# A change to a kernel

A Trainium2 kernel in Tile. Each change is traced through the code before it is run; then its result is given, and at the end why.

## The kernel

This version passes the check below. Parts that the changes do not touch are left out, as marked.

~~~python
import math
from contextlib import ExitStack
import concourse.bass as bass
import concourse.tile as tile
from concourse import mybir
from concourse.masks import make_identity
from concourse._compat import with_exitstack
F32 = mybir.dt.float32
BF16 = mybir.dt.bfloat16
FP8 = mybir.dt.float8e5
I32 = mybir.dt.int32
AF = mybir.ActivationFunctionType
ALU = mybir.AluOpType
P = 128
EPS = 1e-5
NEG = -(2.0**53)
NEG8 = -57344.0
ALPHA = 0.2
@with_exitstack
def general_path(
    ctx: ExitStack,
    tc: tile.TileContext,
# ... lines 23 to 39 left out
):
    nc = tc.nc
    B, N, D = x.shape
    DFF = W1.shape[1]
    H, HD = 8, D // 8
    SLOT = 64
    NT = N // P
    NPAIR = H // 2
    DC = D // P
    FC = DFF // P
    QW = 512
    NQH = N // QW
    TPH = QW // P
    SCALE = 1.0 / math.sqrt(HD)
    const = ctx.enter_context(tc.tile_pool(name="const", bufs=1))
    xp = ctx.enter_context(tc.tile_pool(name="xp", bufs=2))
    adjp = ctx.enter_context(tc.tile_pool(name="adjp", bufs=2))
    mqp = ctx.enter_context(tc.tile_pool(name="mqp", bufs=NT + 2))
    mkp = ctx.enter_context(tc.tile_pool(name="mkp", bufs=NT))
    bigp = ctx.enter_context(tc.tile_pool(name="bigp", bufs=3))
    midp = ctx.enter_context(tc.tile_pool(name="midp", bufs=5))
    rowp = ctx.enter_context(tc.tile_pool(name="rowp", bufs=5))
    tmpp = ctx.enter_context(tc.tile_pool(name="tmpp", bufs=2))
    smallp = ctx.enter_context(tc.tile_pool(name="smallp", bufs=3))
    psc = ctx.enter_context(tc.tile_pool(name="psc", bufs=3, space=bass.MemoryType.PSUM))
    psm = ctx.enter_context(tc.tile_pool(name="psm", bufs=2, space=bass.MemoryType.PSUM))
    def sc_tile(name):
        return psc.tile([P, 2, QW], F32, tag="sc", name=name)
    def ps_tile(shape, name, dtype=F32):
        return psm.tile(shape, dtype, tag="ps", name=name)
    def load_x():
        xt = xp.tile([P, NT, D], F32, tag="x", name=f"x_{b}")
        nc.sync.dma_start(xt, x[bass.ds(bi, 1)].rearrange("o (t p) d -> p (o t) d", p=P))
        return xt
    def load_mask(t):
        a = adjp.tile([P, N], I32, tag="adj", name=f"adj_{b}_{t}")
        nc.sync.dma_start(a, adj[bass.ds(bi, 1), t * P : (t + 1) * P, :].rearrange("o p k -> p (o k)"))
        m = mqp.tile([P, N], BF16, tag="mq", name=f"mq_{b}_{t}")
        nc.vector.tensor_scalar(m, a, 0.0, NEG, op0=ALU.is_le, op1=ALU.mult)
        return m
    ident = const.tile([P, P], F32, name="ident")
    make_identity(nc, ident)
    identb = const.tile([P, P], BF16, name="identb")
    nc.vector.tensor_copy(identb, ident)
    mhalf = const.tile([P, NT], F32, name="mhalf")
    nc.gpsimd.memset(mhalf, -0.5)
    def broadcast_row(src, name):
        t = const.tile([P, D], F32, name=name)
        nc.scalar.dma_start(t, bass.AP(tensor=src.tensor, offset=src.offset, ap=[[0, P], [1, D]]))
        return t
    def columns(src, n, name):
        t = const.tile([P, n], F32, name=name)
        nc.scalar.dma_start(t, bass.AP(tensor=src.tensor, offset=src.offset, ap=[[1, P], [P, n]]))
        return t
    def weight(src, name):
        k, n = src.shape
        t = const.tile([P, k // P, n], F32, name=name)
        nc.scalar.dma_start(t, src.rearrange("(c p) n -> p c n", p=P))
        return t
    g1 = broadcast_row(gamma1, "g1")
    be1 = broadcast_row(beta1, "be1")
    b2r = broadcast_row(b2, "b2r")
# ... lines 102 to 112 left out
    def norm_stats(src, nt, name):
        st = smallp.tile([P, nt, nc.vector.BN_STATS_DIM], F32, tag="st", name=f"st_{name}")
        mv = smallp.tile([P, nt, nc.vector.BN_AGGR_DIM], F32, tag="mv", name=f"mv_{name}")
        for t in range(nt):
            nc.vector.bn_stats(st[:, t, :], src[:, t, :])
            nc.vector.bn_aggr(mv[:, t, :], st[:, t, :])
        ve = smallp.tile([P, nt], F32, tag="ve", name=f"ve_{name}")
        nc.vector.tensor_scalar_add(ve, mv[:, :, 1], EPS)
        rs = smallp.tile([P, nt], F32, tag="rs", name=f"rs_{name}")
        nc.gpsimd.tensor_tensor(rs, ve, mhalf[:, :nt], op=ALU.pow)
        return mv, rs
    def normalize(dst, src, mv, rs, t):
        nc.vector.tensor_scalar(
            dst, src, mv[:, t, 0:1], rs[:, t : t + 1], op0=ALU.subtract, op1=ALU.mult
        )
    b = 0
    with tc.For_i(0, B, 1) as bi:
        xt = load_x()
        mq = [load_mask(t) for t in range(NT)]
        mv, rs = norm_stats(xt, NT, f"a{b}")
        h = midp.tile([P, NT, D], F32, tag="mid", name=f"h_{b}")
# ... lines 134 to 136 left out
        va = bigp.tile([P, NT, H, SLOT], F32, tag="big", name=f"va_{b}")
        nc.gpsimd.memset(va[:, :, :, HD:], 0.0)
        nc.gpsimd.memset(va[:, :, :, HD : HD + 1], 1.0)
        mv, rs = norm_stats(h, NT, f"b{b}")
        kT = bigp.tile([P, NPAIR, N], F32, tag="big", name=f"kT_{b}")
        for t in range(NT):
            nrm = tmpp.tile([P, D], F32, tag="w1", bufs=4, name=f"nrm_{b}_{t}")
# ... lines 144 to 156 left out
        qT = bigp.tile([P, NPAIR, N], F32, tag="big", name=f"qT_{b}")
        for t in range(NT):
            mx = smallp.tile([P, H], F32, tag="mx", name=f"mx_{b}_{t}")
# ... lines 160 to 183 left out
            bad = smallp.tile([P, H], F32, tag="bad", name=f"bad_{b}_{t}")
            nc.vector.tensor_scalar(bad, mx, 1.0e23, 0.0, op0=ALU.mult, op1=ALU.mult)
            qa = tmpp.tile([P, H, SLOT], F32, tag="w2", name=f"qa_{b}_{t}")
# ... lines 187 to 195 left out
        for kt in range(NT):
# ... lines 197 to 199 left out
            m = mkp.tile([P, N], BF16, tag="mk", name=f"mk_{b}_{kt}")
            nc.scalar.copy(m, pt.rearrange("p t q -> p (t q)"))
            mk.append(m)
        def scores(pr, qh, kt):
# ... lines 204 to 216 left out
            e = rowp.tile([P, 2, QW], F32, tag="row", name=f"e_{b}_{pr}_{qh}_{kt}")
# ... lines 218 to 220 left out
        def weigh(pr, qh, kt, e):
# ... lines 222 to 234 left out
            os = tmpp.tile([P, QW], F32, tag="w2", name=f"os_{b}_{pr}_{qh}")
# ... lines 236 to 241 left out
            rl = smallp.tile([P, TPH, 2], F32, tag="rl", name=f"rl_{b}_{pr}_{qh}")
            nc.vector.reciprocal(rl, pt[:, :, :, HD])
            ot = tmpp.tile([P, TPH, 2, HD], F32, tag="w1", bufs=4, name=f"ot_{b}_{pr}_{qh}")
# ... lines 245 to 250 left out
        before = None
# ... lines 252 to 257 left out
        mv, rs = norm_stats(h, NT, f"c{b}")
        for qh in range(NQH):
            y = rowp.tile([P, TPH, D], F32, tag="row", name=f"y_{b}_{qh}")
            yT = midp.tile([P, DC, QW], F32, tag="mid", name=f"yT_{b}_{qh}")
# ... lines 262 to 278 left out
            hid = bigp.tile([P, FC, QW], F32, tag="big", name=f"hid_{b}_{qh}")
# ... lines 280 to 305 left out
        mv, rs = norm_stats(xt, NT, f"d{b}")
        fT = midp.tile([P, DC, N], F32, tag="mid", name=f"fT_{b}")
        for qh in range(NQH):
            ft = rowp.tile([P, TPH, D], F32, tag="row", name=f"ft_{b}_{qh}")
# ... lines 310 to 318 left out
        hT = midp.tile([P, DC, N], F32, tag="mid", name=f"hT_{b}")
        tT = midp.tile([P, DC, N], F32, tag="mid", name=f"tT_{b}")
        def project(dst, wt, src, name, bias=None):
            for oc in range(DC):
                pp = sc_tile(f"{name}_{b}_{oc}")
                for dc in range(DC):
                    for qh in range(NQH):
                        nc.tensor.matmul(
                            pp[:, qh, :],
                            wt[:, dc, oc * P : (oc + 1) * P],
                            src[:, dc, qh * QW : (qh + 1) * QW],
                            start=(dc == 0),
                            stop=(dc == DC - 1),
                        )
                pf = pp.rearrange("p c q -> p (c q)")
                if bias is None:
                    nc.scalar.copy(dst[:, oc, :], pf)
                else:
                    nc.vector.tensor_scalar_add(dst[:, oc, :], pf, bias[:, oc : oc + 1])
# ... lines 338 to 349 left out
        ay = smallp.tile([P, NT], F32, tag="ay", name=f"ay_{b}")
        nc.vector.tensor_copy(ay, pay)
        gw = midp.tile([P, NT, D], F32, tag="mid", name=f"gw_{b}")
        for t0 in range(0, NT, 2):
# ... lines 354 to 364 left out
        def logits(t):
# ... lines 366 to 375 left out
            e = rowp.tile([P, N], F32, tag="row", name=f"e1_{b}_{t}")
# ... lines 377 to 379 left out
            m1 = smallp.tile([P, 3], F32, tag="m1", name=f"m1_{b}_{t}")
# ... lines 381 to 388 left out
            l1 = smallp.tile([P, 2], F32, tag="l1", name=f"l1_{b}_{t}")
# ... lines 390 to 392 left out
        def attend(t, e, l1):
            pt = sc_tile(f"ptp_{b}_{t}").rearrange("p c (k q) -> p (c k) q", q=P)
            for kt in range(NT):
                nc.tensor.transpose(pt[:, kt, :], e[:, kt * P : (kt + 1) * P], ident)
            pT = rowp.tile([P, NT, P], F32, tag="row", name=f"pT_{b}_{t}")
            nc.scalar.copy(pT[:, : NT // 2], pt[:, : NT // 2])
            nc.vector.tensor_copy(pT[:, NT // 2 :], pt[:, NT // 2 :])
            pf = ps_tile([P, D], f"pf_{b}_{t}")
            for dc in range(DC):
                nc.tensor.matmul(
                    pf,
                    fT[:, dc, t * P : (t + 1) * P],
                    wo1[:, dc, :],
                    start=(dc == 0),
                    stop=(dc == DC - 1),
                )
            z = tmpp.tile([P, D], F32, tag="w1", bufs=4, name=f"z_{b}_{t}")
            nc.scalar.copy(z, pf)
            pa = ps_tile([P, D], f"pa_{b}_{t}")
            for kt in range(NT):
                nc.tensor.matmul(
                    pa, pT[:, kt, :], gw[:, kt, :], start=(kt == 0), stop=(kt == NT - 1)
                )
            nc.vector.scalar_tensor_tensor(z, pa, l1[:, 1:2], z, op0=ALU.mult, op1=ALU.add)
            en = tmpp.tile([P, D], F32, tag="w1", bufs=4, name=f"en_{b}_{t}")
            nc.vector.tensor_scalar_min(en, z, 0.0)
            nc.scalar.activation(en, en, AF.Exp)
            nc.vector.tensor_scalar_add(en, en, -1.0)
            nc.vector.scalar_tensor_tensor(z, z, 0.0, en, op0=ALU.max, op1=ALU.add)
            nc.gpsimd.tensor_add(z, z, xt[:, t, :])
            nc.sync.dma_start(out[bass.ds(bi, 1), t * P : (t + 1) * P, :].rearrange("o p d -> p (o d)"), z)
        before = None
# ... lines 425 to 451 left out
):
    nc = tc.nc
    B, N, D = x.shape
    DFF = W1.shape[1]
    H, HD = 8, D // 8
    GH = 4
    NG = H // GH
    NT = N // P
    DC = D // P
    FC = DFF // P
    QW = 512
    NQH = N // QW
    TPH = QW // P
    CW = 256
    NCH = N // CW
    TPC = CW // P
    SCALE = 1.0 / math.sqrt(HD)
    pool = lambda name, bufs, **kw: ctx.enter_context(tc.tile_pool(name=name, bufs=bufs, **kw))
# ... lines 470 to 480 left out
    tmpp = pool("tmpp", 2)
    smallp = pool("smallp", 3)
# ... lines 483 to 485 left out
    def ps_tile(shape, name, dtype=F32):
        return psm.tile(shape, dtype, tag="ps", name=name)
    def fetch_mask(b, t, tag):
        halves = []
        for c in range(0, N, QW):
            a = adjp.tile([P, QW], I32, tag=f"adj{tag}", name=f"adj_{tag}_{b}_{t}_{c}")
            nc.sync.dma_start(a, adj[b, t * P : (t + 1) * P, c : c + QW])
            halves.append(a)
        return b, t, tag, halves
    def convert_mask(b, t, tag, halves, absent):
        m = mqp.tile([P, N], BF16, tag=tag, name=f"{tag}_{b}_{t}")
        for i, a in enumerate(halves):
            nc.vector.tensor_scalar(
                m[:, i * QW : (i + 1) * QW], a, 0.0, absent, op0=ALU.is_le, op1=ALU.mult
            )
        return m
    ident = const.tile([P, P], F32, name="ident")
    make_identity(nc, ident)
    identb = const.tile([P, P], BF16, name="identb")
    nc.vector.tensor_copy(identb, ident)
    ones = const.tile([P, HD], F32, name="ones")
    nc.gpsimd.memset(ones, 1.0)
    minus1 = const.tile([P, 1], F32, name="minus1")
    nc.gpsimd.memset(minus1, -1.0)
    mhalf = const.tile([P, NT], F32, name="mhalf")
    nc.gpsimd.memset(mhalf, -0.5)
    def broadcast_row(src, name):
        t = const.tile([P, D], F32, name=name)
        nc.scalar.dma_start(t, bass.AP(tensor=src.tensor, offset=src.offset, ap=[[0, P], [1, D]]))
        return t
    def columns(src, n, name):
        t = const.tile([P, n], F32, name=name)
        nc.scalar.dma_start(t, bass.AP(tensor=src.tensor, offset=src.offset, ap=[[1, P], [P, n]]))
        return t
    def weight(src, name, pad=0):
        k, n = src.shape
        t = const.tile([P, k // P, n + pad], F32, name=name)
        nc.scalar.dma_start(t[:, :, :n], src.rearrange("(c p) n -> p c n", p=P))
        return t
    g1 = broadcast_row(gamma1, "g1")
    be1 = broadcast_row(beta1, "be1")
    b2r = broadcast_row(b2, "b2r")
# ... lines 528 to 536 left out
    wm = const.tile([P, DC, D], F32, name="wm")
    w_a1 = const.tile([P, DC], F32, name="w_a1")
    def staged(src, name):
        t = ep.tile([P, DC, D], F32, tag="e", name=name)
        nc.scalar.dma_start(t, src.rearrange("(c p) n -> p c n", p=P))
        return t
    def transposed(src, name):
        dst = ep.tile([P, DC, D], F32, tag="e", name=name)
        for oc in range(DC):
            pt = ps_tile([P, DC, P], f"p_{name}_{oc}")
            for ic in range(DC):
                nc.tensor.transpose(pt[:, ic, :], src[:, ic, oc * P : (oc + 1) * P], ident)
            nc.vector.tensor_copy(dst[:, oc, :], pt.rearrange("p c q -> p (c q)"))
        return dst
    def product(dst, lhs, rhs, n, name):
        for oc in range(DC):
            pp = ps_tile([P, n], f"p_{name}_{oc}")
            for kc in range(DC):
                nc.tensor.matmul(
                    pp,
                    lhs[:, kc, oc * P : (oc + 1) * P],
                    rhs[:, kc, :n],
                    start=(kc == 0),
                    stop=(kc == DC - 1),
                )
            nc.vector.tensor_copy(dst[:, oc, :], pp)
    wT = transposed(staged(W, "wl"), "wT")
    waT = transposed(staged(a_12, "wa"), "waT")
    wb = ep.tile([P, DC, D], F32, tag="e", name="wb")
# ... lines 566 to 568 left out
    product(wo2[:, :, D : D + 1], wT, a2c.unsqueeze(2), 1, "w_a2")
    nc.gpsimd.memset(wo2[:, :, D + 1 : D + 2], 0.0)
    def norm_stats(srcs, name):
        nt = len(srcs)
        st = smallp.tile([P, nt, nc.vector.BN_STATS_DIM], F32, tag="st", name=f"st_{name}")
        mv = smallp.tile([P, nt, nc.vector.BN_AGGR_DIM], F32, tag="mv", name=f"mv_{name}")
        for t in range(nt):
            nc.vector.bn_stats(st[:, t, :], srcs[t])
            nc.vector.bn_aggr(mv[:, t, :], st[:, t, :])
        ve = smallp.tile([P, nt], F32, tag="ve", name=f"ve_{name}")
        nc.vector.tensor_scalar_add(ve, mv[:, :, 1], EPS)
        rs = smallp.tile([P, nt], F32, tag="rs", name=f"rs_{name}")
        nc.gpsimd.tensor_tensor(rs, ve, mhalf[:, :nt], op=ALU.pow)
        return mv, rs
    def normalize(dst, src, mv, rs, t):
        nc.vector.tensor_scalar(
            dst, src, mv[:, t, 0:1], rs[:, t : t + 1], op0=ALU.subtract, op1=ALU.mult
        )
    hs = {}
    def prologue(b, st):
        h = hs[b] = hp.tile([P, NT, D], F32, tag="h", name=f"h_{b}")
        for t0 in range(0, NT, TPC):
            nc.sync.dma_start(
                h[:, t0 : t0 + TPC, :],
                x[b, t0 * P : (t0 + TPC) * P, :].rearrange("(t p) d -> p t d", p=P),
            )
        yield
        for t0 in range(0, NT, TPC):
            mv, rs = norm_stats([h[:, t0 + i, :] for i in range(TPC)], f"a{b}_{t0}")
            for i in range(TPC):
                t = t0 + i
                normalize(h[:, t, :], h[:, t, :], mv, rs, i)
                nc.scalar.activation(h[:, t, :], h[:, t, :], AF.Relu)
            yield
        va = st["va"] = vp.tile([P, NT, D], F32, tag="va", name=f"va_{b}")
        kT = st["kT"] = vp.tile([P, NG, N], F32, tag="kT", name=f"kT_{b}")
        for t0 in range(0, NT, TPC):
            mv, rs = norm_stats([h[:, t0 + i, :] for i in range(TPC)], f"b{b}_{t0}")
            for i in range(TPC):
                t = t0 + i
                nrm = tmpp.tile([P, D], F32, tag="w1", bufs=4, name=f"nrm_{b}_{t}")
                normalize(nrm, h[:, t, :], mv, rs, i)
                nc.gpsimd.tensor_mul(nrm, nrm, g1)
                nc.gpsimd.tensor_add(va[:, t, :], nrm, be1)
            yield
            for i in range(TPC):
                t = t0 + i
                pt = ps_tile([P, NG, P], f"ptk_{b}_{t}")
                for g in range(NG):
                    nc.tensor.transpose(pt[:, g, :], va[:, t, g * P : (g + 1) * P], ident)
                nc.scalar.copy(kT[:, :, t * P : (t + 1) * P], pt)
            yield
    def turn_masks(b, qh, st):
        m = st[qh] = mkp.tile([P, NT, QW], FP8, tag="mk", name=f"mk_{b}_{qh}")
        ts = list(range(qh * TPH, (qh + 1) * TPH))
        raw = fetch_mask(b, ts[0], "a")
        yield
        mq = convert_mask(*raw, NEG8)
        raw = fetch_mask(b, ts[1], "a")
        for i in range(TPH):
            yield
            pt = ps_tile([P, NT, P], f"ptm_{b}_{qh}_{i}", BF16)
            for kt in range(NT):
                nc.tensor.transpose(pt[:, kt, :], mq[:, kt * P : (kt + 1) * P], identb)
            nc.scalar.copy(m[:, :, i * P : (i + 1) * P], pt, saturate=False)
            if i + 1 < TPH:
                mq = convert_mask(*raw, NEG8)
            if i + 2 < TPH:
                raw = fetch_mask(b, ts[i + 2], "a")
    scored, weighed, totalled = [], [], []
    def total(b, qh, g, os, acc):
        den = ps_tile([P, QW], f"den_{b}_{g}_{qh}")
        for j in range(GH):
            nc.tensor.matmul(
                den[j * HD : (j + 1) * HD, :], ones, acc[j // 2][:, j % 2, :], start=True, stop=True
            )
        ds = tmpp.tile([P, QW], F32, tag="w2", bufs=3, name=f"ds_{b}_{g}_{qh}")
        nc.scalar.copy(ds, den)
        totalled.append((b, qh, g, ds, os))
    def finish(b, qh, g, ds, os):
        h = hs[b]
        pts = []
        for n, c in (("ds", ds), ("os", os)):
            pt = ps_tile([P, TPH, P], f"pt{n}_{b}_{g}_{qh}")
            for t in range(TPH):
                nc.tensor.transpose(pt[:, t, :], c[:, t * P : (t + 1) * P], ident)
            pts.append(pt.rearrange("p t (j d) -> p t j d", d=HD))
        rl = smallp.tile([P, TPH, GH], F32, tag="rl", name=f"rl_{b}_{g}_{qh}")
        nc.vector.reciprocal(rl, pts[0][:, :, :, 0])
        ot = tmpp.tile([P, TPH, GH, HD], F32, tag="w2", bufs=3, name=f"ot_{b}_{g}_{qh}")
        nc.vector.tensor_mul(ot, pts[1], rl.unsqueeze(3).to_broadcast([P, TPH, GH, HD]))
        ho = h[:, qh * TPH : (qh + 1) * TPH, g * P : (g + 1) * P]
        nc.gpsimd.tensor_add(ho, ho, ot.rearrange("p t j d -> p t (j d)"))
    def attention(b, st):
        va, kT = st["va"], st["kT"]
        def scores(qh, g, kt):
            qs = slice(qh * QW, (qh + 1) * QW)
            sc = psc.tile([P, GH, QW], F32, tag="sc", name=f"s_{b}_{g}_{qh}_{kt}")
# ... lines 667 to 677 left out
            for i in range(2):
                e = ep.tile([P, 2, QW], F32, tag="e", name=f"e_{b}_{g}_{qh}_{kt}_{i}")
# ... lines 680 to 684 left out
        def weigh(qh, g, kt, es):
            if kt == 0:
                acc[g, qh] = pso.tile([P, QW], F32, tag="o", name=f"o_{b}_{g}_{qh}")
# ... lines 688 to 696 left out
            if kt == NT - 1:
                c = tmpp.tile([P, QW], F32, tag="w2", bufs=3, name=f"os_{b}_{g}_{qh}")
                nc.vector.tensor_copy(c, o)
                weighed.append((b, qh, g, c, sums[g, qh]))
        sums = {}
        def add_up(qh, g, kt, es):
            if kt == 0:
                sums[g, qh] = [
                    accp.tile([P, 2, QW], F32, tag=f"acc{i}", name=f"acc_{b}_{g}_{qh}_{i}")
                    for i in range(2)
                ]
            for e, a in zip(es, sums[g, qh]):
                nc.gpsimd.dma_start(a, e, accum_op=ALU.bypass if kt == 0 else ALU.add)
        units = [(qh, g, kt) for qh in range(NQH) for g in range(NG) for kt in range(NT)]
        for u in units:
            es = scores(*u)
            go_on()
            scored.append([(weigh, (*u, es)), (add_up, (*u, es))])
            yield
    def go_on():
        was_weighed, was_totalled = weighed[:], totalled[:]
        weighed.clear()
        totalled.clear()
        if scored:
            for f, args in scored.pop():
                f(*args)
        for args in was_weighed:
            total(*args)
        for args in was_totalled:
            finish(*args)
    def close_attention():
        for _ in range(3):
            go_on()
            yield
    def rest(b, tail):
        h = hs[b]
        xt = []
        for t in range(NT):
            xt.append(xbp.tile([P, D], F32, tag="xb", name=f"xb_{b}_{t}"))
            nc.sync.dma_start(xt[t], x[b, t * P : (t + 1) * P, :])
        def prepare(c):
            ts = range(c * TPC, (c + 1) * TPC)
            mv, rs = norm_stats([h[:, t, :] for t in ts], f"c{b}_{c}")
            y = tmpp.tile([P, TPC, D], F32, tag="y", name=f"y_{b}_{c}")
            for i, t in enumerate(ts):
                normalize(y[:, i, :], h[:, t, :], mv, rs, i)
                nc.gpsimd.tensor_add(h[:, t, :], h[:, t, :], b2r)
                nc.gpsimd.tensor_add(xt[t], xt[t], h[:, t, :])
            return y
        def turn(c, y):
            yT = tmpp.tile([P, DC, CW], F32, tag="yT", name=f"yT_{b}_{c}")
            pt = ps_tile([P, DC, CW], f"pty_{b}_{c}")
            for dc in range(DC):
                for i in range(TPC):
                    nc.tensor.transpose(
                        pt[:, dc, i * P : (i + 1) * P], y[:, i, dc * P : (dc + 1) * P], ident
                    )
            for dc in range(DC):
                nc.vector.tensor_scalar(
                    yT[:, dc, :],
                    pt[:, dc, :],
                    g2[:, dc : dc + 1],
                    be2[:, dc : dc + 1],
                    op0=ALU.mult,
                    op1=ALU.add,
                )
            return yT
        def expand(c, yT):
            hid = midp.tile([P, FC, CW], F32, tag="mid", name=f"hid_{b}_{c}")
            for f0 in range(0, FC, 2):
                ph = ps_tile([P, 2, CW], f"ph_{b}_{c}_{f0}")
                for i in range(2):
                    for dc in range(DC):
                        nc.tensor.matmul(
                            ph[:, i, :],
                            w1[:, dc, (f0 + i) * P : (f0 + i + 1) * P],
                            yT[:, dc, :],
                            start=(dc == 0),
                            stop=(dc == DC - 1),
                        )
                nc.vector.tensor_tensor(
                    hid[:, f0 : f0 + 2, :],
                    ph,
                    b1c[:, f0 : f0 + 2].unsqueeze(2).to_broadcast([P, 2, CW]),
                    op=ALU.add,
                )
                yield 1.75, True
            nc.scalar.activation(hid, hid, AF.Gelu)
            return hid
        def contract(c, hid):
            for i in range(TPC):
                t = c * TPC + i
                po = ps_tile([P, D], f"po_{b}_{t}")
                for f in range(FC):
                    nc.tensor.matmul(
                        po,
                        hid[:, f, i * P : (i + 1) * P],
                        w2[:, f, :],
                        start=(f == 0),
                        stop=(f == FC - 1),
                    )
                nc.vector.tensor_add(xt[t], po, xt[t])
                yield 3.5, True
        def prepare1(c):
            mv, rs = norm_stats(xt[c * TPC : (c + 1) * TPC], f"d{b}_{c}")
            ft = tmpp.tile([P, TPC, D], F32, tag="y", name=f"ft_{b}_{c}")
            for i in range(TPC):
                normalize(ft[:, i, :], xt[c * TPC + i], mv, rs, i)
            return ft
        def turn1(c, ft, fT):
            pt = ps_tile([P, DC, CW], f"ptf_{b}_{c}")
            for i in range(TPC):
                for dc in range(DC):
                    nc.tensor.transpose(
                        pt[:, dc, i * P : (i + 1) * P], ft[:, i, dc * P : (dc + 1) * P], ident
                    )
            nc.scalar.activation(fT[:, :, c * CW : (c + 1) * CW], pt, AF.Relu)
        def project(qh, oc, fT, tT):
            pp = ps_tile([P, QW], f"ptT_{b}_{oc}_{qh}")
            for dc in range(DC):
                nc.tensor.matmul(
                    pp,
                    wm[:, dc, oc * P : (oc + 1) * P],
                    fT[:, dc, qh * QW : (qh + 1) * QW],
                    start=(dc == 0),
                    stop=(dc == DC - 1),
                )
            nc.scalar.activation(
                tT[:, oc, qh * QW : (qh + 1) * QW], pp, AF.Identity, bias=w_a1[:, oc : oc + 1]
            )
        def values(t, fT, gw):
            pg = ps_tile([P, D + 2], f"pg_{b}_{t}")
            for dc in range(DC):
                nc.tensor.matmul(
                    pg,
                    fT[:, dc, t * P : (t + 1) * P],
                    wo2[:, dc, :],
                    start=(dc == 0),
                    stop=(dc == DC - 1),
                )
            (nc.vector.tensor_copy if t % 2 else nc.scalar.copy)(gw[:, t, :], pg)
        def logits(t, c, e):
            lg = ps_tile([P, QW], f"lg_{b}_{t}_{c}")
            for dc in range(DC):
                nc.tensor.matmul(
                    lg,
                    tT[:, dc, t * P : (t + 1) * P],
                    fT[:, dc, c * QW : (c + 1) * QW],
                    start=(dc == 0),
                    stop=(dc == DC - 1),
                )
            nc.scalar.activation(
                e[:, c * QW : (c + 1) * QW], lg, AF.Identity, bias=gw[:, t, D : D + 1]
            )
        def soften(t, e, mq):
            m1 = smallp.tile([P, 3], F32, tag="m1", name=f"m1_{b}_{t}")
            nc.vector.tensor_tensor_reduce(
                e, e, mq, 1.0, -3.0e38, op0=ALU.add, op1=ALU.max, accum_out=m1[:, 0:1]
            )
            nc.vector.scalar_tensor_tensor(e, e, ALPHA, e, op0=ALU.mult, op1=ALU.max)
            nc.vector.scalar_tensor_tensor(
                m1[:, 1:2], m1[:, 0:1], ALPHA, m1[:, 0:1], op0=ALU.mult, op1=ALU.max
            )
            nc.vector.tensor_scalar_mul(m1[:, 2:3], m1[:, 1:2], -1.0)
            l1 = smallp.tile([P, 2], F32, tag="l1", name=f"l1_{b}_{t}")
            nc.scalar.activation(e, e, AF.Exp, bias=m1[:, 2:3], accum_out=l1[:, 0:1])
            nc.vector.reciprocal(l1[:, 1:2], l1[:, 0:1])
            return l1
        def turn_weights(t, e, half):
            pt = ps_tile([P, TPH, P], f"ptp_{b}_{t}_{half}")
            for i in range(TPH):
                k = half * TPH + i
                nc.tensor.transpose(pt[:, i, :], e[:, k * P : (k + 1) * P], ident)
            pT = lp1.tile([P, TPH, P], F32, tag="pT", bufs=3, name=f"pT_{b}_{t}_{half}")
            nc.scalar.copy(pT, pt)
            return pT
        def own(t):
            z = tmpp.tile([P, D], F32, tag="w1", bufs=4, name=f"z_{b}_{t}")
            pf = ps_tile([P, D], f"pf_{b}_{t}")
            for dc in range(DC):
                nc.tensor.matmul(
                    pf,
                    fT[:, dc, t * P : (t + 1) * P],
                    wo1[:, dc, :],
                    start=(dc == 0),
                    stop=(dc == DC - 1),
                )
            nc.scalar.activation(z, pf, AF.Identity, bias=minus1)
            return z
        def attend(t, pTs, l1, z):
            pa = ps_tile([P, D], f"pa_{b}_{t}")
            for kt in range(NT):
                nc.tensor.matmul(
                    pa,
                    pTs[kt // TPH][:, kt % TPH, :],
                    gw[:, kt, :D],
                    start=(kt == 0),
                    stop=(kt == NT - 1),
                )
            nc.vector.scalar_tensor_tensor(z, pa, l1[:, 1:2], z, op0=ALU.mult, op1=ALU.add)
            en = tmpp.tile([P, D], F32, tag="w1", bufs=4, name=f"en_{b}_{t}")
            nc.scalar.activation(en, z, AF.Exp, bias=ones[:, 0:1])
            nc.vector.scalar_tensor_tensor(en, en, 1.0, xt[t], op0=ALU.min, op1=ALU.add)
            nc.vector.scalar_tensor_tensor(z, z, -1.0, en, op0=ALU.max, op1=ALU.add)
            nc.sync.dma_start(out[b, t * P : (t + 1) * P, :], z)
        y = {0: prepare(0), 1: prepare(1)}
        yield 0.0, True
        yT = {0: turn(0, y[0])}
        yield 0.5, True
        hid = {0: (yield from expand(0, yT[0]))}
        yT[1] = turn(1, y[1])
        yield 0.5, True
        yield from tail()
        y[2] = prepare(2)
        hid[1] = yield from expand(1, yT[1])
        y[3] = prepare(3)
        yT[2] = turn(2, y[2])
        yield 0.5, True
        yield from contract(0, hid[0])
        hid[2] = yield from expand(2, yT[2])
        yT[3] = turn(3, y[3])
        yield 0.5, True
        yield from contract(1, hid[1])
        ft = {0: prepare1(0)}
        hid[3] = yield from expand(3, yT[3])
        ft[1] = prepare1(1)
        yield from contract(2, hid[2])
        fT = midp.tile([P, DC, N], F32, tag="mid", name=f"fT_{b}")
        turn1(0, ft[0], fT)
        yield 0.5, False
        turn1(1, ft[1], fT)
        yield 0.5, True
        ft[2] = prepare1(2)
        yield from contract(3, hid[3])
        tT = midp.tile([P, DC, N], F32, tag="mid", name=f"tT_{b}")
        gw = midp.tile([P, NT, D + 2], F32, tag="gw", bufs=1, name=f"gw_{b}")
        ft[3] = prepare1(3)
        raw = fetch_mask(b, 0, "b")
        for qh in range(NQH):
            for oc in range(DC):
                project(qh, oc, fT, tT)
                yield 1.75, True
                if (qh, oc) == (0, 1):
                    turn1(2, ft[2], fT)
                    yield 0.5, True
                for i in range(2):
                    values(qh * TPH + oc * 2 + i, fT, gw)
                    yield 0.9, i == 1
                if (qh, oc) == (0, 1):
                    turn1(3, ft[3], fT)
                    yield 0.5, True
        mq = convert_mask(*raw, NEG)
        raw = fetch_mask(b, 1, "b")
        def weights(t, e):
            pTs = [turn_weights(t, e, i) for i in range(2)]
            return pTs, own(t)
        before = None
        for t in range(NT):
            e = lp1.tile([P, N], F32, tag="e1", name=f"e1_{b}_{t}")
            for c in range(NQH):
                logits(t, c, e)
                yield 1.75, c == NQH - 1
            l1 = soften(t, e, mq)
            if before is not None:
                pTs, z = weights(before[0], before[1])
                yield 1.75, True
            if t + 1 < NT:
                mq = convert_mask(*raw, NEG)
            if t + 2 < NT:
                raw = fetch_mask(b, t + 2, "b")
            if before is not None:
                attend(before[0], pTs, before[2], z)
                yield 3.5, False
            before = (t, e, l1)
        def tail():
            pTs, z = weights(before[0], before[1])
            yield 1.75, True
            attend(before[0], pTs, before[2], z)
            yield 3.5, True
        return tail
    B_US = 151.0
    def spread(pieces, n, start, end):
        yield start
        for i, _ in enumerate(pieces):
            yield start + (end - start) * (i + 1) / n
    states = [{} for _ in range(B + 1)]
    def stream_a():
        for b in range(B):
            yield from spread(attention(b, states[b]), 32, b, b + 1)
        yield from spread(close_attention(), 3, B, B + 0.05)
    def stream_b():
        tail = lambda: iter([(5.3, True)])
        for b in range(B):
            done = 0.0
            place = b + 0.95
            yield place
            pieces = rest(b, tail)
            while True:
                try:
                    us, others = next(pieces)
                except StopIteration as end:
                    tail = end.value
                    break
                done += us
                if others:
                    place = b + 1 + done / B_US
                yield place
        for _ in tail():
            yield B + 1
    def stream_c():
        for b in range(B):
            yield from spread(prologue(b, states[b]), 13, b - 0.6, b - 0.05)
    def stream_m():
        for b in range(B):
            for qh in range(NQH):
                yield from spread(turn_masks(b, qh, states[b]), 5, b + 0.5 * qh - 0.44, b + 0.5 * qh - 0.03)
    streams = [stream_a(), stream_b(), stream_c(), stream_m()]
    places = [next(s, None) for s in streams]
    while any(p is not None for p in places):
        i = min((p, i) for i, p in enumerate(places) if p is not None)[1]
        places[i] = next(streams[i], None)
    last = None
    for i in nc.cur_bb.bb.instructions:
        if i.engine == mybir.EngineType.PE:
            if last is not None:
                tc.add_manual_dep(
                    i,
                    last,
                    mybir.DependencyInfo(
                        mybir.DependencyClass.NoSync, mybir.DependencyReason.DATA
                    ),
                    reason="order",
                )
            last = i.name
BOUND = 72.0
def kernel_body(tc, x, adj, gamma1, beta1, *rest):
    nc = tc.nc
    D = x.shape[2]
    with tc.tile_pool(name="bound", bufs=1) as pool:
        r = pool.tile([1, 2, D], F32, name="bound_rows")
        for i, src in enumerate((gamma1, beta1)):
            nc.sync.dma_start(
                r[:, i, :], bass.AP(tensor=src.tensor, offset=src.offset, ap=[[0, 1], [1, D]])
            )
        m = pool.tile([1, 2], F32, name="bound_max")
        nc.vector.tensor_reduce(
            m, r, axis=mybir.AxisListType.X, op=ALU.max, apply_absolute_value=True
        )
        s = pool.tile([1, 1], F32, name="bound_sum")
        nc.vector.tensor_scalar_mul(s, m[:, 1:2], math.sqrt(32.0))
        nc.vector.scalar_tensor_tensor(s, m[:, 0:1], 16.0, s, op0=ALU.mult, op1=ALU.add)
        flag = pool.tile([1, 1], I32, name="bounded")
        nc.vector.tensor_scalar(
            flag, s, math.sqrt(BOUND * math.sqrt(32.0)), None, op0=ALU.is_le
        )
        bounded = nc.values_load(flag[0:1, 0:1], min_val=0, max_val=1)
    with tc.If(bounded > 0) as cond:
        fast_path(tc, x, adj, gamma1, beta1, *rest)
    with cond.Else():
        general_path(tc, x, adj, gamma1, beta1, *rest)
_INS = [
# ... lines 1058 to 1061 left out
def kernel(**inputs):
# ... lines 1063 to 1068 left out
    arrays, args = {}, []
    for name in _INS:
        a = _np.ascontiguousarray(inputs[name])
        arrays[f"in_{name}_dram"] = a
        args.append(nc.dram_tensor(f"in_{name}_dram", a.shape, _mybir.dt.from_np(a.dtype), kind="ExternalInput").ap())
    shape = inputs["x"].shape
    args.append(nc.dram_tensor("out_0_dram", shape, _mybir.dt.float32, kind="ExternalOutput").ap())
# ... lines 1076 to 1080 left out
~~~

## The check

Each version is built for the chip and then run in the instruction-level simulator with its race detector on. The run must end, and the outputs must be finite and agree with the reference within bounds. A version can fail by a data race, a semaphore race, a deadlock, NaN or inf, wrong values, a read of memory that it has not written, or a refusal by the build. The simulator fills memory that was never written with NaN and refuses most reads of bytes that still belong to an earlier tile. Tile gives a tile its slot at its first write; tiles of one tag take their slots in the order in which the code first writes them, while other ready work may be reordered; a deadlock over slots is found when the kernel is built.

## Change 1, to the kernel above

~~~diff
--- before.py
+++ after.py
@@ -584,39 +584,72 @@
         nc.vector.tensor_scalar(
             dst, src, mv[:, t, 0:1], rs[:, t : t + 1], op0=ALU.subtract, op1=ALU.mult
         )
+    clock = [0.0]
+    deferred = []
+    def defer(us, f):
+        deferred.append((clock[0] + us, len(deferred), f))
+    def run_deferred():
+        while True:
+            due = [d for d in deferred if d[0] <= clock[0]]
+            if not due:
+                return
+            d = min(due, key=lambda d: d[:2])
+            deferred.remove(d)
+            d[2]()
     hs = {}
     def prologue(b, st):
         h = hs[b] = hp.tile([P, NT, D], F32, tag="h", name=f"h_{b}")
-        for t0 in range(0, NT, TPC):
-            nc.sync.dma_start(
-                h[:, t0 : t0 + TPC, :],
-                x[b, t0 * P : (t0 + TPC) * P, :].rearrange("(t p) d -> p t d", p=P),
-            )
-        yield
-        for t0 in range(0, NT, TPC):
-            mv, rs = norm_stats([h[:, t0 + i, :] for i in range(TPC)], f"a{b}_{t0}")
-            for i in range(TPC):
-                t = t0 + i
-                normalize(h[:, t, :], h[:, t, :], mv, rs, i)
-                nc.scalar.activation(h[:, t, :], h[:, t, :], AF.Relu)
-            yield
         va = st["va"] = vp.tile([P, NT, D], F32, tag="va", name=f"va_{b}")
         kT = st["kT"] = vp.tile([P, NG, N], F32, tag="kT", name=f"kT_{b}")
-        for t0 in range(0, NT, TPC):
-            mv, rs = norm_stats([h[:, t0 + i, :] for i in range(TPC)], f"b{b}_{t0}")
-            for i in range(TPC):
-                t = t0 + i
+        stats = {}
+        def load(i):
+            ts = slice(i * TPC, (i + 1) * TPC)
+            nc.sync.dma_start(
+                h[:, ts, :], x[b, i * CW : (i + 1) * CW, :].rearrange("(t p) d -> p t d", p=P)
+            )
+        def measure(i, which):
+            stats[which, i] = norm_stats(
+                [h[:, i * TPC + j, :] for j in range(TPC)], f"{which}{b}_{i}"
+            )
+        def rectify(i):
+            mv, rs = stats["a", i]
+            nm = smallp.tile([P, TPC], F32, tag="nm", name=f"nm_{b}_{i}")
+            nc.vector.scalar_tensor_tensor(
+                nm, mv[:, :, 0], -1.0, rs, op0=ALU.mult, op1=ALU.mult
+            )
+            for j in range(TPC):
+                t = i * TPC + j
+                nc.scalar.activation(
+                    h[:, t, :], h[:, t, :], AF.Relu, bias=nm[:, j : j + 1], scale=rs[:, j : j + 1]
+                )
+        def value(i):
+            mv, rs = stats["b", i]
+            for j in range(TPC):
+                t = i * TPC + j
                 nrm = tmpp.tile([P, D], F32, tag="w1", bufs=4, name=f"nrm_{b}_{t}")
-                normalize(nrm, h[:, t, :], mv, rs, i)
+                normalize(nrm, h[:, t, :], mv, rs, j)
                 nc.gpsimd.tensor_mul(nrm, nrm, g1)
                 nc.gpsimd.tensor_add(va[:, t, :], nrm, be1)
-            yield
-            for i in range(TPC):
-                t = t0 + i
+        def turn(i):
+            for j in range(TPC):
+                t = i * TPC + j
                 pt = ps_tile([P, NG, P], f"ptk_{b}_{t}")
                 for g in range(NG):
                     nc.tensor.transpose(pt[:, g, :], va[:, t, g * P : (g + 1) * P], ident)
                 nc.scalar.copy(kT[:, :, t * P : (t + 1) * P], pt)
+        steps = [
+            load,
+            lambda i: measure(i, "a"),
+            rectify,
+            lambda i: measure(i, "b"),
+            value,
+            turn,
+        ]
+        for k in range(NCH + len(steps) - 1):
+            for n in reversed(range(len(steps))):
+                if 0 <= k - n < NCH:
+                    steps[n](k - n)
+            clock[0] += 0.9 * (k >= 5)
             yield
     def turn_masks(b, qh, st):
         m = st[qh] = mkp.tile([P, NT, QW], FP8, tag="mk", name=f"mk_{b}_{qh}")
@@ -631,6 +664,7 @@
             for kt in range(NT):
                 nc.tensor.transpose(pt[:, kt, :], mq[:, kt * P : (kt + 1) * P], identb)
             nc.scalar.copy(m[:, :, i * P : (i + 1) * P], pt, saturate=False)
+            clock[0] += 0.5
             if i + 1 < TPH:
                 mq = convert_mask(*raw, NEG8)
             if i + 2 < TPH:
@@ -717,13 +751,14 @@
         was_weighed, was_totalled = weighed[:], totalled[:]
         weighed.clear()
         totalled.clear()
+        for args in was_weighed:
+            total(*args)
         if scored:
             for f, args in scored.pop():
                 f(*args)
-        for args in was_weighed:
-            total(*args)
         for args in was_totalled:
             finish(*args)
+        clock[0] += 2.0
     def close_attention():
         for _ in range(3):
             go_on()
@@ -734,22 +769,24 @@
         for t in range(NT):
             xt.append(xbp.tile([P, D], F32, tag="xb", name=f"xb_{b}_{t}"))
             nc.sync.dma_start(xt[t], x[b, t * P : (t + 1) * P, :])
+        y = {}
         def prepare(c):
             ts = range(c * TPC, (c + 1) * TPC)
             mv, rs = norm_stats([h[:, t, :] for t in ts], f"c{b}_{c}")
-            y = tmpp.tile([P, TPC, D], F32, tag="y", name=f"y_{b}_{c}")
-            for i, t in enumerate(ts):
-                normalize(y[:, i, :], h[:, t, :], mv, rs, i)
-                nc.gpsimd.tensor_add(h[:, t, :], h[:, t, :], b2r)
-                nc.gpsimd.tensor_add(xt[t], xt[t], h[:, t, :])
-            return y
-        def turn(c, y):
+            def apply():
+                y[c] = tmpp.tile([P, TPC, D], F32, tag="y", name=f"y_{b}_{c}")
+                for i, t in enumerate(ts):
+                    normalize(y[c][:, i, :], h[:, t, :], mv, rs, i)
+                    nc.gpsimd.tensor_add(h[:, t, :], h[:, t, :], b2r)
+                    nc.gpsimd.tensor_add(xt[t], xt[t], h[:, t, :])
+            defer(3.0, apply)
+        def turn(c):
             yT = tmpp.tile([P, DC, CW], F32, tag="yT", name=f"yT_{b}_{c}")
             pt = ps_tile([P, DC, CW], f"pty_{b}_{c}")
             for dc in range(DC):
                 for i in range(TPC):
                     nc.tensor.transpose(
-                        pt[:, dc, i * P : (i + 1) * P], y[:, i, dc * P : (dc + 1) * P], ident
+                        pt[:, dc, i * P : (i + 1) * P], y[c][:, i, dc * P : (dc + 1) * P], ident
                     )
             for dc in range(DC):
                 nc.vector.tensor_scalar(
@@ -781,7 +818,7 @@
                     op=ALU.add,
                 )
                 yield 1.75, True
-            nc.scalar.activation(hid, hid, AF.Gelu)
+            defer(1.0, lambda: nc.scalar.activation(hid, hid, AF.Gelu))
             return hid
         def contract(c, hid):
             for i in range(TPC):
@@ -797,18 +834,20 @@
                     )
                 nc.vector.tensor_add(xt[t], po, xt[t])
                 yield 3.5, True
+        ft = {}
         def prepare1(c):
             mv, rs = norm_stats(xt[c * TPC : (c + 1) * TPC], f"d{b}_{c}")
-            ft = tmpp.tile([P, TPC, D], F32, tag="y", name=f"ft_{b}_{c}")
-            for i in range(TPC):
-                normalize(ft[:, i, :], xt[c * TPC + i], mv, rs, i)
-            return ft
-        def turn1(c, ft, fT):
+            def apply():
+                ft[c] = tmpp.tile([P, TPC, D], F32, tag="y", name=f"ft_{b}_{c}")
+                for i in range(TPC):
+                    normalize(ft[c][:, i, :], xt[c * TPC + i], mv, rs, i)
+            defer(3.0, apply)
+        def turn1(c, fT):
             pt = ps_tile([P, DC, CW], f"ptf_{b}_{c}")
             for i in range(TPC):
                 for dc in range(DC):
                     nc.tensor.transpose(
-                        pt[:, dc, i * P : (i + 1) * P], ft[:, i, dc * P : (dc + 1) * P], ident
+                        pt[:, dc, i * P : (i + 1) * P], ft[c][:, i, dc * P : (dc + 1) * P], ident
                     )
             nc.scalar.activation(fT[:, :, c * CW : (c + 1) * CW], pt, AF.Relu)
         def project(qh, oc, fT, tT):
@@ -850,17 +889,21 @@
             )
         def soften(t, e, mq):
             m1 = smallp.tile([P, 3], F32, tag="m1", name=f"m1_{b}_{t}")
-            nc.vector.tensor_tensor_reduce(
-                e, e, mq, 1.0, -3.0e38, op0=ALU.add, op1=ALU.max, accum_out=m1[:, 0:1]
-            )
-            nc.vector.scalar_tensor_tensor(e, e, ALPHA, e, op0=ALU.mult, op1=ALU.max)
-            nc.vector.scalar_tensor_tensor(
-                m1[:, 1:2], m1[:, 0:1], ALPHA, m1[:, 0:1], op0=ALU.mult, op1=ALU.max
-            )
-            nc.vector.tensor_scalar_mul(m1[:, 2:3], m1[:, 1:2], -1.0)
             l1 = smallp.tile([P, 2], F32, tag="l1", name=f"l1_{b}_{t}")
-            nc.scalar.activation(e, e, AF.Exp, bias=m1[:, 2:3], accum_out=l1[:, 0:1])
-            nc.vector.reciprocal(l1[:, 1:2], l1[:, 0:1])
+            def mask():
+                nc.vector.tensor_tensor_reduce(
+                    e, e, mq, 1.0, -3.0e38, op0=ALU.add, op1=ALU.max, accum_out=m1[:, 0:1]
+                )
+                nc.vector.scalar_tensor_tensor(e, e, ALPHA, e, op0=ALU.mult, op1=ALU.max)
+                nc.vector.scalar_tensor_tensor(
+                    m1[:, 1:2], m1[:, 0:1], ALPHA, m1[:, 0:1], op0=ALU.mult, op1=ALU.max
+                )
+                nc.vector.tensor_scalar_mul(m1[:, 2:3], m1[:, 1:2], -1.0)
+            def exponentiate():
+                nc.scalar.activation(e, e, AF.Exp, bias=m1[:, 2:3], accum_out=l1[:, 0:1])
+            defer(1.0, mask)
+            defer(4.5, exponentiate)
+            defer(6.5, lambda: nc.vector.reciprocal(l1[:, 1:2], l1[:, 0:1]))
             return l1
         def turn_weights(t, e, half):
             pt = ps_tile([P, TPH, P], f"ptp_{b}_{t}_{half}")
@@ -895,55 +938,61 @@
                 )
             nc.vector.scalar_tensor_tensor(z, pa, l1[:, 1:2], z, op0=ALU.mult, op1=ALU.add)
             en = tmpp.tile([P, D], F32, tag="w1", bufs=4, name=f"en_{b}_{t}")
-            nc.scalar.activation(en, z, AF.Exp, bias=ones[:, 0:1])
-            nc.vector.scalar_tensor_tensor(en, en, 1.0, xt[t], op0=ALU.min, op1=ALU.add)
-            nc.vector.scalar_tensor_tensor(z, z, -1.0, en, op0=ALU.max, op1=ALU.add)
-            nc.sync.dma_start(out[b, t * P : (t + 1) * P, :], z)
-        y = {0: prepare(0), 1: prepare(1)}
+            def store():
+                nc.vector.scalar_tensor_tensor(en, en, 1.0, xt[t], op0=ALU.min, op1=ALU.add)
+                nc.vector.scalar_tensor_tensor(z, z, -1.0, en, op0=ALU.max, op1=ALU.add)
+                nc.sync.dma_start(out[b, t * P : (t + 1) * P, :], z)
+            defer(1.0, lambda: nc.scalar.activation(en, z, AF.Exp, bias=ones[:, 0:1]))
+            defer(3.0, store)
+        prepare(0)
         yield 0.0, True
-        yT = {0: turn(0, y[0])}
+        prepare(1)
+        yield 0.0, True
+        yT = {0: turn(0)}
         yield 0.5, True
         hid = {0: (yield from expand(0, yT[0]))}
-        yT[1] = turn(1, y[1])
+        yT[1] = turn(1)
         yield 0.5, True
         yield from tail()
-        y[2] = prepare(2)
+        prepare(2)
         hid[1] = yield from expand(1, yT[1])
-        y[3] = prepare(3)
-        yT[2] = turn(2, y[2])
+        yT[2] = turn(2)
         yield 0.5, True
+        prepare(3)
         yield from contract(0, hid[0])
         hid[2] = yield from expand(2, yT[2])
-        yT[3] = turn(3, y[3])
+        yT[3] = turn(3)
         yield 0.5, True
+        prepare1(0)
         yield from contract(1, hid[1])
-        ft = {0: prepare1(0)}
         hid[3] = yield from expand(3, yT[3])
-        ft[1] = prepare1(1)
+        prepare1(1)
         yield from contract(2, hid[2])
         fT = midp.tile([P, DC, N], F32, tag="mid", name=f"fT_{b}")
-        turn1(0, ft[0], fT)
-        yield 0.5, False
-        turn1(1, ft[1], fT)
+        turn1(0, fT)
         yield 0.5, True
-        ft[2] = prepare1(2)
-        yield from contract(3, hid[3])
+        prepare1(2)
+        po = contract(3, hid[3])
+        yield next(po)
+        turn1(1, fT)
+        yield 0.5, True
+        yield from po
         tT = midp.tile([P, DC, N], F32, tag="mid", name=f"tT_{b}")
         gw = midp.tile([P, NT, D + 2], F32, tag="gw", bufs=1, name=f"gw_{b}")
-        ft[3] = prepare1(3)
+        prepare1(3)
         raw = fetch_mask(b, 0, "b")
         for qh in range(NQH):
             for oc in range(DC):
                 project(qh, oc, fT, tT)
                 yield 1.75, True
                 if (qh, oc) == (0, 1):
-                    turn1(2, ft[2], fT)
+                    turn1(2, fT)
                     yield 0.5, True
                 for i in range(2):
                     values(qh * TPH + oc * 2 + i, fT, gw)
                     yield 0.9, i == 1
                 if (qh, oc) == (0, 1):
-                    turn1(3, ft[3], fT)
+                    turn1(3, fT)
                     yield 0.5, True
         mq = convert_mask(*raw, NEG)
         raw = fetch_mask(b, 1, "b")
@@ -988,7 +1037,7 @@
         tail = lambda: iter([(5.3, True)])
         for b in range(B):
             done = 0.0
-            place = b + 0.95
+            place = b + 0.93
             yield place
             pieces = rest(b, tail)
             while True:
@@ -997,15 +1046,19 @@
                 except StopIteration as end:
                     tail = end.value
                     break
+                clock[0] += us
                 done += us
-                if others:
+                if done == 0.0:
+                    place += 0.03
+                elif others:
                     place = b + 1 + done / B_US
                 yield place
-        for _ in tail():
+        for us, _ in tail():
+            clock[0] += us
             yield B + 1
     def stream_c():
         for b in range(B):
-            yield from spread(prologue(b, states[b]), 13, b - 0.6, b - 0.05)
+            yield from spread(prologue(b, states[b]), 9, b - 0.6, b - 0.05)
     def stream_m():
         for b in range(B):
             for qh in range(NQH):
@@ -1015,19 +1068,19 @@
     while any(p is not None for p in places):
         i = min((p, i) for i, p in enumerate(places) if p is not None)[1]
         places[i] = next(streams[i], None)
-    last = None
+        run_deferred()
+    clock[0] += 100.0
+    run_deferred()
+    last = {}
     for i in nc.cur_bb.bb.instructions:
-        if i.engine == mybir.EngineType.PE:
-            if last is not None:
-                tc.add_manual_dep(
-                    i,
-                    last,
-                    mybir.DependencyInfo(
-                        mybir.DependencyClass.NoSync, mybir.DependencyReason.DATA
-                    ),
-                    reason="order",
-                )
-            last = i.name
+        if i.engine in last:
+            tc.add_manual_dep(
+                i,
+                last[i.engine],
+                mybir.DependencyInfo(mybir.DependencyClass.NoSync, mybir.DependencyReason.DATA),
+                reason="order",
+            )
+        last[i.engine] = i.name
 BOUND = 72.0
 def kernel_body(tc, x, adj, gamma1, beta1, *rest):
     nc = tc.nc
~~~

### Trace

1. The hunks, in order.
 - `clock`, `deferred`, `defer`, `run_deferred`: Python-side delay of emission.
 - `prologue`: six staggered steps over `NCH` chunks; new smallp tag `nm`; ReLU takes `bias=nm`, `scale=rs`.
 - `turn_masks`: clock += 0.5.
 - `go_on`: `total` moves ahead of weigh/add_up; clock += 2.0.
 - `prepare`, `prepare1`: the tag `y` tiles are written 3.0 later, under `y[c]`, `ft[c]`.
 - `expand`: Gelu on `hid` 1.0 later.
 - `soften`: mask at 1.0, Exp at 4.5, reciprocal of `l1` at 6.5.
 - `attend`: Exp into `en` at 1.0, store at 3.0.
 - Main sequence reordered; `place` starts at b+0.93; prologue spread over 9.
 - The order chain now covers every engine.

2. Sizes. `GH` = 4 heads fill 128 partitions (`kT` has `NG` groups of P), so HD = 32, D = 256, DC = NG = 2. Four chunks (`prepare(0..3)`) give N = 1024, NT = 8, NQH = 2, and 2·2·8 = 32 units, as `spread(..., 32, ...)` says. FC is not printed; 8 is taken, which gives expand 4·1.75 = 7. The finding below does not use it.

3. Prologue. Step k runs turn(k-5), value(k-4), measure b(k-3), rectify(k-2), measure a(k-1), load(k). At k=0 only load(0) runs; at k=4 value(0), b(1), rectify(2), a(3); at k=8 turn(3). Every reader follows its producer by at least one step. Live `mv`/`rs` tiles: value frees one before b is measured, and rectify frees one before a is measured, so at most 2 of 3 slots. `nm` = -mean·rs, and relu(rs·h + nm) is the same normalization. ScalarE computes func(scale·in + bias) with per-partition operands, as the Trainium skill's ScalarE page states. This hunk closes.

4. `go_on`. `total` uses `acc` from the earlier call, whose add_up DMAs were emitted there. The new `weighed` entry is taken in the next call, since `was_weighed` was copied first. Unit 31 is weighed in piece 32, totalled in 33, finished in 34, at place b+1.0625. `prepare(2)` comes at done = 13.25 or 13.3, place about b+1.088, later. Bodies of weigh and scores are partly left out.

5. Does `turn(0)` find `y[0]`? `prepare(0)` is emitted at b+0.93, `turn(0)` at b+0.99. Attention pieces at b+0.9375 and b+0.96875 add 2·2.0 = 4.0 ≥ 3.0, so `apply` has run. `y[1]` has expand(0)'s 7; `y[2]` has expand(1)'s 7; `y[3]` and `ft[0..2]` have at least 3.5 of contract work. `ft[3]` has the projections. Tag `y` has two slots: ft0/ft1, then ft1/ft2, then ft2/ft3 are live, never three. `prepare1(0)` follows contract(0), so its `xt` is complete.

6. `attend`'s deferrals: after it comes `yield 3.5`, so Exp (1.0) and store (3.0) both run in the next `run_deferred`, in that order. In the final `tail` the closing `clock[0] += 100.0` flushes them. The `w1` tag's four slots hold z, en and a passing nrm.

7. `soften`. The readers of its deferred results are `turn_weights(before)` (reads `e`, needs Exp) and `attend` (reads `l1[:, 1:2]`, needs the reciprocal). Middle trip, t ≥ 2: after soften(t-1) come 1.75 (weights), 3.5 (attend), 1.75 + 1.75 (logits) = 8.75 before weights(t-1). That exceeds 4.5 and 6.5. Last trip: soften(7), then 1.75 + 3.5 = 5.25 ≥ 4.5 before tail's weights, then 1.75 more makes 7.0 ≥ 6.5 before attend(7). These close.

8. First trip: is Exp of tile 0 emitted before weights(0)? At t=0 `before` is None, so after soften(0) there is no yield until t=1's two logits yields: 1.75 + 1.75 = 3.5. Then soften(1) and `weights(before[0], before[1])` run in the same `next`. Exp is due at 4.5. Only another stream's clock can supply the missing 1.0.

9. For an early batch: with FC = 8, done is about 83.0 at soften(0), place b+1.5497, and 86.5 after t=1's logits, place b+1.5728. Attention piece 18 of the next batch sits at b+1.5625, between them, and adds 2.0: clock 5.5 ≥ 4.5. After weights' 1.75 it is 7.25 ≥ 6.5. So those batches hold.

10. For the last batch, b = B-1: attention ends at place B, and `close_attention` at B+0.05. `stream_c` and `stream_m` end below B. soften(0) comes after at least the 5.3/5.25 tail, all contracts and projections, near B+0.55. No other stream can move the clock. So it stands at +3.5 when weights(0) runs: Exp not due.
 The transposes of `e_0` are therefore emitted before `exponentiate`. Dependencies follow the code's order, so `pT` takes masked logits rather than exponentials, on every schedule.

11. Continue. After `yield 1.75, True` the clock is +5.25. `run_deferred` emits Exp (4.5), which writes `l1[:, 0:1]` and gives `l1_0` its slot. The reciprocal is due at 6.5 and stays queued. Then `attend(before[0], pTs, before[2], z)` emits
 `nc.vector.scalar_tensor_tensor(z, pa, l1[:, 1:2], z, ...)`.
 No instruction has written column 1 of that tile. Only after attend's 3.5 does the reciprocal come, at 8.75. So the read meets either bytes of an earlier `l1` tile in the three-slot tag (B > 1) or unwritten NaN (B = 1).

12. Remaining places. At t=0 `convert_mask` for tile 1 is emitted before mask(0) reads `mq` of tile 0, with no yield between. Two tag `b` masks are then live; if that tag had one slot, the DVE order chain would close a cycle. The `mqp` depth is in left-out lines, so this stays open. `nm` adds only a few bytes per partition. The per-engine chain follows emission order, so by itself it adds no backward edge.

13. Weighing. Certain from printed lines: in the last batch, row tile 0's reciprocal column is read before any write to it, with `e_0` transposed before Exp. The unwritten `l1[:, 1:2]` read stops the run at that instruction. A slot deadlock over `mq` is only possible. The forecast is a failure by a read of bytes the tile never wrote.

Verdict before the run: it reads memory that it has not written, or goes out of bounds (chance of passing: 5 in 100).

### Result

The version read memory that it had not written, or went out of bounds.

~~~text
RuntimeError: Attempt to read data for sbuf tensor l1_15_0_29352 (id: 4761) accessed memory that's potentially conflicting with
  - l1_14_5_28570 (line 892, id: 4650)
~~~

## Why change 1 failed

Another version passed the same check. Against the failing version (the hunks that bear on the fault; 4 others are left out):

~~~diff
--- before.py
+++ after.py
@@ -588,9 +588,10 @@
     deferred = []
     def defer(us, f):
         deferred.append((clock[0] + us, len(deferred), f))
-    def run_deferred():
+        return clock[0] + us
+    def run_deferred(until=0.0):
         while True:
-            due = [d for d in deferred if d[0] <= clock[0]]
+            due = [d for d in deferred if d[0] <= max(until, clock[0])]
             if not due:
                 return
             d = min(due, key=lambda d: d[:2])
@@ -903,8 +907,8 @@
                 nc.scalar.activation(e, e, AF.Exp, bias=m1[:, 2:3], accum_out=l1[:, 0:1])
             defer(1.0, mask)
             defer(4.5, exponentiate)
-            defer(6.5, lambda: nc.vector.reciprocal(l1[:, 1:2], l1[:, 0:1]))
-            return l1
+            ready = defer(6.5, lambda: nc.vector.reciprocal(l1[:, 1:2], l1[:, 0:1]))
+            return l1, ready
         def turn_weights(t, e, half):
             pt = ps_tile([P, TPH, P], f"ptp_{b}_{t}_{half}")
             for i in range(TPH):
@@ -996,7 +1000,8 @@
                     yield 0.5, True
         mq = convert_mask(*raw, NEG)
         raw = fetch_mask(b, 1, "b")
-        def weights(t, e):
+        def weights(t, e, l1):
+            run_deferred(l1[1])
             pTs = [turn_weights(t, e, i) for i in range(2)]
             return pTs, own(t)
         before = None
@@ -1007,20 +1012,20 @@
                 yield 1.75, c == NQH - 1
             l1 = soften(t, e, mq)
             if before is not None:
-                pTs, z = weights(before[0], before[1])
+                pTs, z = weights(*before)
                 yield 1.75, True
             if t + 1 < NT:
                 mq = convert_mask(*raw, NEG)
             if t + 2 < NT:
                 raw = fetch_mask(b, t + 2, "b")
             if before is not None:
-                attend(before[0], pTs, before[2], z)
+                attend(before[0], pTs, before[2][0], z)
                 yield 3.5, False
             before = (t, e, l1)
         def tail():
-            pTs, z = weights(before[0], before[1])
+            pTs, z = weights(*before)
             yield 1.75, True
-            attend(before[0], pTs, before[2], z)
+            attend(before[0], pTs, before[2][0], z)
             yield 3.5, True
         return tail
     B_US = 151.0
~~~

In `soften` the change turns the Exp into `defer(4.5, exponentiate)` and the reciprocal into `defer(6.5, ...)`, and nothing ties their readers to those times. For tile 0, `before` is None, so only the two logits yields of tile 1 (1.75 + 1.75 = 3.5) lie between `soften(0)` and `weights`. In the last batch the attention, mask and prologue streams have ended, so nothing else moves `clock`. After `yield 1.75, True` it stands at 5.25: Exp is emitted and writes `l1[:, 0:1]`, which gives the tile its slot. `attend` then reads `l1[:, 1:2]`; the reciprocal comes only at 8.75. With `bufs=3`, `l1_15_0` follows 14_7 and 14_6 into the slot of `l1_14_5`, the pair that the message names.

The message's rule: most reads of bytes that still belong to an earlier tile are refused, and this read of `l1[:, 1:2]` is one of them. In the passing kernel `soften` issued Exp and reciprocal at once.

Repair: `soften` returns `ready`, and `weights` calls `run_deferred(l1[1])`, whose `until` flushes whatever is still queued of the tile's mask, Exp and reciprocal before the transposes. That is a cure; it also removes the transposes of `e` before Exp.

The output on a chip would be wrong too: by the emitted code, unexponentiated logits would be scaled by stale bytes (not run).

The trace in hindsight. One remark proved false, without effect on the verdict. Step 6 lets the closing `clock[0] += 100.0` flush the final `tail`'s Exp and store, but that `tail` also ends with `yield 3.5, True`, which moves the clock past 1.0 and 3.0, so the ordinary `run_deferred` emits both. Steps 8, 10 and 11 decided it: 3.5 against 4.5 at `weights`, no other stream left in the last batch, then 5.25 against 6.5 at `attend`. The message's `l1_15_0` read against `l1_14_5` fits tile 0 of a last batch 15 and a tag of three slots, so the B = 1 case falls away.

Step 9 rested on the guess FC = 8 from step 2; its 83.0, 86.5 and 5.5 recount correctly on that guess, and the error naming batch 15 agrees with earlier batches holding.

Step 12's doubt over two live `mq` masks is settled: the failing version was built and reached the simulator, and the passing version keeps that order. The second fault, `e_0` transposed before Exp, is absent from the passing version.

To carry over. When emission is deferred by a software clock, recount for each reader the clock advance since the `defer` on the first trip and in the last batch, where other streams no longer advance it. Check every column the reader uses, since a first write to another column already gives the tile its slot.
